# A change to a kernel

A Trainium2 kernel in Tile. Each change is traced through the code before it is run; then its result is given, and at the end why.

## The inputs

From the reference program:

~~~python
kernel_name = 'mk_conv_seq_d2_conv_nchw64_00641c'
def setup_inputs(seed: int = 0):
    np.random.seed(seed)
    _w = jnp.asarray
    def _rec_inputs():
        import jax
        import jax.numpy as jnp
        _gk = jax.random.key(seed)
        x = -0.0005207 + 1.001 * jax.random.normal(jax.random.fold_in(_gk, 1), (8, 64, 64, 64), jnp.float32)
        return x
    x = _rec_inputs()
    def _L0_conv_setup():
        import jax, jax.numpy as jnp
        import numpy as np
        B, C, H, W = (8, 64, 64, 64)
        C8 = C // 8
        key = jax.random.key(seed)
        ks = jax.random.split(key, 4)
        x = jax.random.normal(ks[0], (B, C, H, W), dtype=jnp.float32)
        Wf = jax.random.normal(ks[1], (C8, C), dtype=jnp.float32) * (1.0 / np.sqrt(C))
        Wg = jax.random.normal(ks[2], (C8, C), dtype=jnp.float32) * (1.0 / np.sqrt(C))
        Wh = jax.random.normal(ks[3], (C, C), dtype=jnp.float32) * (1.0 / np.sqrt(C))
        bf = jnp.zeros((C8,), dtype=jnp.float32)
        bg = jnp.zeros((C8,), dtype=jnp.float32)
        bh = jnp.zeros((C,), dtype=jnp.float32)
        return {'x': x, 'Wf': Wf, 'bf': bf, 'Wg': Wg, 'bg': bg, 'Wh': Wh, 'bh': bh}
    _L0_conv_all = _L0_conv_setup()
    _L0_conv_in = {k: v for k, v in _L0_conv_all.items() if k in ('Wf', 'bf', 'Wg', 'bg', 'Wh', 'bh', )}
    del _L0_conv_all
    def _L1_conv_setup():
        import jax, jax.numpy as jnp
        import numpy as np
        GROUPS = 8
        EPS = 1e-05
        def group_norm(x, gamma, beta):
            b, c, h, w = x.shape
            xg = x.reshape(b, GROUPS, c // GROUPS, h, w)
            mu = jnp.mean(xg, axis=(2, 3, 4), keepdims=True)
            var = jnp.mean((xg - mu) ** 2, axis=(2, 3, 4), keepdims=True)
            xn = ((xg - mu) * jax.lax.rsqrt(var + EPS)).reshape(b, c, h, w)
            return xn * gamma[None, :, None, None] + beta[None, :, None, None]
        key = jax.random.key(seed)
        ks = jax.random.split(key, 4)
        b, c, h, w = (4, 64, 64, 64)
        x = jax.random.normal(ks[0], (b, c, h, w), dtype=jnp.float32)
        gamma = jnp.ones((c,), dtype=jnp.float32)
        beta = jnp.zeros((c,), dtype=jnp.float32)
        w_qkv = jax.random.normal(ks[1], (3 * c, c), dtype=jnp.float32) * (1.0 / np.sqrt(c))
        b_qkv = jnp.zeros((3 * c,), dtype=jnp.float32)
        w_proj = jax.random.normal(ks[2], (c, c), dtype=jnp.float32) * (1.0 / np.sqrt(c))
        b_proj = jnp.zeros((c,), dtype=jnp.float32)
        return {'x': x, 'gamma': gamma, 'beta': beta, 'w_qkv': w_qkv, 'b_qkv': b_qkv, 'w_proj': w_proj, 'b_proj': b_proj}
    _L1_conv_all = _L1_conv_setup()
    _L1_conv_in = {k: v for k, v in _L1_conv_all.items() if k in ('gamma', 'beta', 'w_qkv', 'b_qkv', 'w_proj', 'b_proj', )}
    del _L1_conv_all
    return {
        "x": x,
        "L0_conv_Wf": _L0_conv_in["Wf"],
        "L0_conv_bf": _L0_conv_in["bf"],
        "L0_conv_Wg": _L0_conv_in["Wg"],
        "L0_conv_bg": _L0_conv_in["bg"],
        "L0_conv_Wh": _L0_conv_in["Wh"],
        "L0_conv_bh": _L0_conv_in["bh"],
        "L1_conv_gamma": _L1_conv_in["gamma"],
        "L1_conv_beta": _L1_conv_in["beta"],
        "L1_conv_w_qkv": _L1_conv_in["w_qkv"],
        "L1_conv_b_qkv": _L1_conv_in["b_qkv"],
        "L1_conv_w_proj": _L1_conv_in["w_proj"],
        "L1_conv_b_proj": _L1_conv_in["b_proj"],
    }
~~~

## The kernel

This version passes the check below. Parts that the changes do not touch are left out, as marked.

~~~python
from contextlib import ExitStack
import concourse.bass as bass
import concourse.tile as tile
from concourse import mybir
from concourse.bass import ds, ts
from concourse.masks import make_identity
from concourse._compat import with_exitstack
F32 = mybir.dt.float32
F32R = mybir.dt.float32r
I32 = mybir.dt.int32
AF = mybir.ActivationFunctionType
ALU = mybir.AluOpType
AX = mybir.AxisListType
PSUM = bass.MemoryType.PSUM
GROUPS = 8
EPS = 1e-5
CW = 512
P = 128
SUM_MIN = 1e-10
SUM_MAX = 1e18
def column(src):
    return src.rearrange("(c o) -> c o", o=1)
@with_exitstack
def kernel_body(
# ... lines 25 to 27 left out
    WfT: bass.AP,
    bf: bass.AP,
    WgT: bass.AP,
    bg: bass.AP,
    WhT: bass.AP,
    bh: bass.AP,
    gamma: bass.AP,
    beta: bass.AP,
    WqkvT: bass.AP,
    bqkv: bass.AP,
    WpT: bass.AP,
    bp: bass.AP,
    out: bass.AP,
):
    nc = tc.nc
    args = (x, WfT, bf, WgT, bg, WhT, bh, gamma, beta, WqkvT, bqkv, WpT, bp, out)
    flag = ctx.enter_context(tc.tile_pool(name="flag", bufs=1))
    n_bad = flag.tile([1, 1], I32, name="n_bad")
    fast_path(tc, n_bad, *args)
    reg = nc.values_load(n_bad[0:1, 0:1], min_val=0, max_val=P)
    with tc.If(reg > 0):
        general_path(tc, *args)
@with_exitstack
def fast_path(
    ctx, tc, n_bad, x, WfT, bf, WgT, bg, WhT, bh, gamma, beta, WqkvT, bqkv, WpT, bp, out
):
    nc = tc.nc
    B, C, N = x.shape
    C8 = WfT.shape[1]
    NH = N // 2
    NC = NH // CW
    NT = NH // P
    TPC = CW // P
    GS = C // GROUPS
    const = ctx.enter_context(tc.tile_pool(name="const", bufs=1))
    xpool = ctx.enter_context(tc.tile_pool(name="xpool", bufs=3))
    proj = ctx.enter_context(tc.tile_pool(name="proj", bufs=2))
    ppool = ctx.enter_context(tc.tile_pool(name="ppool", bufs=7))
    work = ctx.enter_context(tc.tile_pool(name="work", bufs=2))
    small = ctx.enter_context(tc.tile_pool(name="small", bufs=2))
# ... lines 68 to 73 stand in the diff
        for k in range(2):
            for h in range(2):
                nc.sync.dma_start(
                    t[ts(h, C), ts(k, NH // 2)], x[b, :, ds(h * NH + k * (NH // 2), NH // 2)]
                )
        x_tiles[b] = t
    def both(name, src):
        t = const.tile([P, 1], F32, name=name)
# ... lines 82 to 95 stand in the diff
    fgb = const.tile([P, 1], F32, name="fgb")
    for h in range(2):
        for i, (w, bias) in enumerate(((WfT, bf), (WgT, bg))):
            nc.scalar.dma_start(w1[ts(h, C), i, :], w)
            nc.gpsimd.dma_start(
                fgb[ts(2 * h + i, 4 * C8), :], bias.unsqueeze(0).broadcast_to([4, C8])
            )
    wfg = const.tile([P, 2, 4, C8], F32, name="wfg")
    nc.vector.tensor_copy(wfg, w1.unsqueeze(2).broadcast_to([P, 2, 4, C8]))
    wfg = wfg.rearrange("p i s c -> p (i s c)")
    lane, low = const.tile([P, 1], I32, name="lane"), const.tile([P, 1], I32, name="low")
    nc.gpsimd.iota(lane, pattern=[[0, 1]], base=0, channel_multiplier=1)
    nc.vector.tensor_scalar(
        low, lane, 1, 2 * C8, op0=ALU.logical_shift_right, op1=ALU.bitwise_and
    )
    nc.vector.tensor_tensor(low, low, lane, op=ALU.bitwise_and)
    nc.vector.tensor_single_scalar(low, low, 1, op=ALU.logical_shift_right)
    nc.vector.tensor_tensor(low, low, lane, op=ALU.bitwise_xor)
# ... lines 114 to 120 stand in the diff
    ones = const.tile([P, 32], F32, name="ones")
    nc.vector.memset(ones, 1.0)
    gavg = const.tile([P, 2, GROUPS, GS], F32, name="gavg")
    nc.gpsimd.memset(gavg, 0.5 / GS)
    for h in range(2):
        for half in range(2):
            rows = gavg[ts(half, C), h, :, :]
            nc.gpsimd.affine_select(
                out=rows, in_=rows, compare_op=ALU.is_ge, fill=0.0,
                base=0, pattern=[[-GS, GROUPS], [0, GS]], channel_multiplier=1,
            )
            nc.gpsimd.affine_select(
                out=rows, in_=rows, compare_op=ALU.is_ge, fill=0.0,
                base=GS - 1, pattern=[[GS, GROUPS], [0, GS]], channel_multiplier=-1,
            )
    gavg = gavg.rearrange("p h g s -> p (h g s)")
# ... lines 137 to 211 stand in the diff
                zs = work.tile([P, CW], F32, tag="zs", name=f"zs_{n}")
                nc.scalar.copy(zs, z[:, 0, :])
                for h in range(2):
                    for p in range(2):
                        row = 32 * (2 * h + p)
                        nc.sync.dma_start(zt[ts(h, C), p, :], zs[row : row + 1, :])
            def reciprocals():
                zh = small.tile([P, QP], F32, tag="zh", name=f"zh_{n}")
                nc.vector.tensor_add(zh, zt[:, 0, :], zt[:, 1, :])
                rt = stash[:, ts(index, QP)]
                nc.vector.reciprocal(rt, zh)
                dealt = recips[index]
                nc.sync.dma_start(dealt, rt)
                for h in range(2):
# ... lines 226 to 235 stand in the diff
        scale = 1.0
        banks = 1
        group = 3
        def before(self):
            def begin():
                fg = proj.tile([P, 3, NH], F32R, tag="parts", name=f"fg_{self.name}")
                self.f, self.g = fg[:, 0, :], fg[:, 1, :]
                self.vt = proj.tile([P, 2, NT, C], F32, tag="vt", name=f"vt_{self.name}")
                self.st = small.tile(
# ... lines 245 to 252 stand in the diff
            n = f"{self.name}_{k}"
            xt = x_tiles[self.b]
# ... lines 255 to 261 stand in the diff
            full = work.tile([P, 2, CW], F32, tag="full", bufs=1, name=f"full_{n}")
            nc.scalar.activation(full, ps, AF.Identity, bias=fgb)
            high = work.tile([P, 2, CW], F32R, tag="high", bufs=1, name=f"high_{n}")
            nc.vector.tensor_copy(high, full)
            split = work.tile([P, 2, CW], F32R, tag="split", bufs=1, name=f"split_{n}")
            nc.vector.scalar_tensor_tensor(
                split, high.bitcast(F32), lowmask, full, op0=ALU.mult, op1=ALU.add
            )
            for j in range(2):
                cols = ts(2 * k + j, CW)
                for h in range(2):
                    for p in range(2):
                        rows = ts(2 * h + p, 32)
                        for i, (dst, half) in enumerate(((self.f, h), (self.g, p))):
                            nc.sync.dma_start(
                                dst[rows, cols].bitcast(F32),
                                split[ts(2 * j + i, 32), half, :].bitcast(F32),
                            )
# ... lines 280 to 294 stand in the diff
            nc.vector.bn_stats(self.st[:, c, :], xc)
    class Layer1(Attention):
        kind = 1
        scale = C**-0.5
        banks = 2
        group = 2
        def __init__(self, b, st):
            super().__init__(b)
# ... lines 303 to 308 stand in the diff
            self.mu, self.a = mu, small.tile([P, 1], F32, tag="a", name=f"a_{n}")
            def channels():
# ... lines 311 to 324 stand in the diff
                nc.vector.tensor_single_scalar(
                    guess, ve.bitcast(I32), 1, op=ALU.logical_shift_right
                )
                nc.vector.tensor_scalar(
                    guess, guess, -1.0, float(0x5F3759DF), op0=ALU.mult, op1=ALU.add
                )
                y = guess.bitcast(F32)
                w = small.tile([P, 1], F32, tag="w", name=f"w_{n}")
                for i in range(4):
                    nc.vector.scalar_tensor_tensor(w, y, y, ve, op0=ALU.mult, op1=ALU.mult)
# ... lines 335 to 405 stand in the diff
    def run_until(s):
# ... lines 407 to 424 stand in the diff
        nonlocal acc, esum, first
        at, c = seq[i]
        t, p = divmod(j, 2)
        n = f"{at.name}_{c}"
        if j == 0:
            acc = [
                ps_a.tile([P, CW], F32, tag="a", name=f"acc_{n}_{m}") for m in range(at.banks)
            ]
            esum = work.tile([P, 2, 2, CW], F32, tag="esum", name=f"esum_{n}")
        at.weigh(acc, e[:, p], t, p, j == 0, j == 2 * NT - 1)
        if p == 0:
            return
        if t == 0:
            first = e
        else:
            nc.vector.tensor_add(esum, first if t == 1 else esum, e)
# ... lines 441 to 450 stand in the diff
            at_step(now + delay + 4, result)
    for i, (at, c) in enumerate(seq):
        j = 0
        while j < 2 * NT:
            blocks = range(j, min(j + at.group, 2 * NT))
            group = []
            for j in blocks:
                t, p = divmod(j, 2)
                ps = ps_s.tile([P, 2, CW], F32, tag="s", name=f"s_{at.name}_{c}_{j}")
                at.scores(ps, t, p, c)
                group.append((j, ps))
            new = []
            for j, ps in group:
                t, p = divmod(j, 2)
                if p == 0:
                    e = ppool.tile([P, 2, 2, CW], F32, tag="e", name=f"e_{at.name}_{c}_{t}")
                nc.scalar.activation(e[:, p], ps, AF.Exp, scale=at.scale)
                new.append((i, j, e))
            j = blocks[-1] + 1
            now = i * NT + j // 2 - 1
            run_until(now)
            for r in ready:
                weigh(*r, now)
            ready = new
    for r in ready:
        weigh(*r, len(seq) * NT)
    run_until((len(seq) + 2) * NT)
    ok = work.tile(list(stash.shape), F32, tag="zs", name="ok")
    nc.vector.tensor_scalar(ok, stash, 1.0 / SUM_MAX, None, op0=ALU.is_ge)
    nc.vector.scalar_tensor_tensor(ok, stash, 1.0 / SUM_MIN, ok, op0=ALU.is_le, op1=ALU.mult)
    least = small.tile([P, 1], F32, tag="least", name="least")
    nc.vector.tensor_reduce(least, ok, axis=AX.X, op=ALU.min)
# ... lines 483 to 489 stand in the diff
    ctx, tc, x, WfT, bf, WgT, bg, WhT, bh, gamma, beta, WqkvT, bqkv, WpT, bp, out
):
    nc = tc.nc
    B, C, N = x.shape
    C8 = WfT.shape[1]
    NT = N // P
    NC = N // CW
    GS = C // GROUPS
    NR = 4
    NH = N // 2
    const = ctx.enter_context(tc.tile_pool(name="g_const", bufs=1))
    xpool = ctx.enter_context(tc.tile_pool(name="g_xpool", bufs=1))
    ppool = ctx.enter_context(tc.tile_pool(name="g_ppool", bufs=3))
    work = ctx.enter_context(tc.tile_pool(name="g_work", bufs=2))
    small = ctx.enter_context(tc.tile_pool(name="g_small", bufs=2))
    ps_s = ctx.enter_context(tc.tile_pool(name="g_ps_s", bufs=3, space=PSUM))
    ps_a = ctx.enter_context(tc.tile_pool(name="g_ps_a", bufs=2, space=PSUM))
    wf = const.tile([C, P], F32, name="wf")
    wg = const.tile([C, P], F32, name="wg")
    fb = const.tile([P, 1], F32, name="fb")
    gb = const.tile([P, 1], F32, name="gb")
    for t in (wf, wg, fb, gb):
        nc.vector.memset(t, 0.0)
    for r in range(NR):
        nc.gpsimd.affine_select(
            out=gb, in_=gb, compare_op=ALU.not_equal, fill=1.0,
            base=-(32 * r + C8), pattern=[[0, 1]], channel_multiplier=1,
        )
    for r in range(NR):
        nc.sync.dma_start(wf[:, ds(32 * r, C8)], WfT)
        nc.sync.dma_start(wg[:, ds(32 * r, C8)], WgT)
        nc.sync.dma_start(fb[ds(32 * r, C8), :], column(bf))
        nc.sync.dma_start(gb[ds(32 * r, C8), :], column(bg))
    wh = const.tile([C, C], F32, name="wh")
    nc.sync.dma_start(wh, WhT)
    wq = const.tile([C, P], F32, name="wq")
    wk = const.tile([C, P], F32, name="wk")
    wv = const.tile([C, C], F32, name="wv")
    wp = const.tile([C, C], F32, name="wp")
    qb = const.tile([P, 1], F32, name="qb")
    kb = const.tile([P, 1], F32, name="kb")
    vb = const.tile([C, 1], F32, name="vb")
    pb = const.tile([C, 1], F32, name="pb")
    hb = const.tile([C, 1], F32, name="hb")
    gam = const.tile([C, 1], F32, name="gam")
    bet = const.tile([C, 1], F32, name="bet")
    for r in range(2):
        nc.sync.dma_start(wq[:, ts(r, C)], WqkvT[:, 0:C])
        nc.sync.dma_start(wk[:, ts(r, C)], WqkvT[:, C : 2 * C])
        nc.sync.dma_start(qb[ts(r, C), :], column(bqkv[0:C]))
        nc.sync.dma_start(kb[ts(r, C), :], column(bqkv[C : 2 * C]))
    nc.sync.dma_start(wv, WqkvT[:, 2 * C : 3 * C])
    nc.sync.dma_start(wp, WpT)
    nc.sync.dma_start(vb, column(bqkv[2 * C : 3 * C]))
    nc.sync.dma_start(pb, column(bp))
    nc.sync.dma_start(hb, column(bh))
    nc.sync.dma_start(gam, column(gamma))
    nc.sync.dma_start(bet, column(beta))
    ident = const.tile([P, P], F32, name="ident")
    make_identity(nc, ident)
    gavg = const.tile([C, GROUPS, GS], F32, name="gavg")
    nc.gpsimd.memset(gavg, 1.0 / GS)
    nc.gpsimd.affine_select(
        out=gavg, in_=gavg, compare_op=ALU.is_ge, fill=0.0,
        base=0, pattern=[[-GS, GROUPS], [0, GS]], channel_multiplier=1,
    )
    nc.gpsimd.affine_select(
        out=gavg, in_=gavg, compare_op=ALU.is_ge, fill=0.0,
        base=GS - 1, pattern=[[GS, GROUPS], [0, GS]], channel_multiplier=-1,
    )
    gavg = gavg.rearrange("p g s -> p (g s)")
    pbe = const.tile([C, 1], F32, name="pbe")
    t0 = ps_s.tile([P, 2, CW], F32, tag="s", name="pbe_ps")
    nc.tensor.matmul(t0[:C, 0, 0:1], wp, vb, start=True, stop=True)
    nc.vector.tensor_add(pbe, t0[:C, 0, 0:1], pb)
# ... lines 565 to 569 left out
    k_hi = const.tile([P, NH], F32, name="k_hi")
    nc.gpsimd.memset(k_sb[C : C + 1, :], 1.0)
    vts = []
    for i in range(2):
        t = const.tile([P, NT, P], F32, name=f"vt_{i}")
        nc.gpsimd.memset(t[:, :, C:P], 1.0)
        vts.append(t)
    def values_t(vt, src, w, c, name):
        ps = ps_s.tile([P, 2, CW], F32, tag="s", name=name)
        for t in range(CW // P):
            nc.tensor.matmul(ps[:, 0, ts(t, C)], src[:, ts(t, P)], w, start=True, stop=True)
        nc.vector.tensor_copy(
            vt[:, ds(c * (CW // P), CW // P), 0:C],
            ps[:, 0, 0 : (CW // P) * C].rearrange("p (t c) -> p t c", c=C),
        )
    def shift_rows(mx, rows, name):
        negm = small.tile([P, NT], F32, tag="negm", name=f"negm_{name}")
        nc.vector.tensor_reduce(negm, mx, axis=AX.X, op=ALU.max, negate=True)
        ps = ps_s.tile([P, 2, CW], F32, tag="s", name=f"negm_ps_{name}")
        nc.tensor.transpose(ps[:NT, 0, 0:P], negm, ident)
        row = small.tile([NT, P], F32, tag="negr", name=f"negr_{name}")
        nc.vector.tensor_copy(row, ps[:NT, 0, 0:P])
        for r in rows:
            nc.sync.dma_start(r.rearrange("o (t p) -> o t p", p=P), row)
    def normalised(acc, name):
        rden = work.tile([C, CW], F32, tag="rden", name=f"rden_{name}")
        nc.vector.reciprocal(rden, acc[C:P, :])
        o = work.tile([C, CW], F32, tag="o", name=f"o_{name}")
        nc.vector.tensor_mul(o, acc[0:C, :], rden)
        return o
    class Layer0:
        kind = 0
        scale = 1.0
        def __init__(self, xt, vt):
            self.x, self.vt, self.name = xt, vt, "g0"
            self.chunks = [0, 2, 4, 6, 1, 3, 5, 7]
            self.keys = [
                ((2 * h) * (NT // NR) + t, (2 * h + 1) * (NT // NR) + t)
                for t in range(NT // NR)
                for h in range(NR // 2)
            ]
        def before(self):
            self.mx = small.tile([P, NT, NC // 2], F32, tag="mx", name=f"mx_{self.name}")
            yield from (lambda c=c: self.project(c) for c in range(NC))
            yield from (
                lambda i=i, k=k: self.piece(i, k) for i in range(NT) for k in range(NC // 2)
            )
            rows = [f_sb[ds(32 * r + C8, 1), :] for r in range(NR)]
            yield lambda: shift_rows(self.mx, rows, self.name)
        def project(self, c):
            xc = self.x[:, ts(c, CW)]
            ps = ps_s.tile([P, 2, CW], F32, tag="s", name=f"fg_{self.name}_{c}")
            nc.tensor.matmul(ps[:, 0, :], wf, xc, start=True, stop=True)
            nc.tensor.matmul(ps[:, 1, :], wg, xc, start=True, stop=True)
            nc.scalar.activation(f_sb[:, ts(c, CW)], ps[:, 0, :], AF.Identity, bias=fb)
            r = c // 2
            nc.vector.tensor_scalar_add(
                g_sb[ts(r, 32), ts(c % 2, CW)], ps[ts(r, 32), 1, :], gb[ts(r, 32), :]
            )
            values_t(self.vt, xc, wh, c, f"h_{self.name}_{c}")
        def piece(self, i, k):
            ps = ps_s.tile([P, 2, CW], F32, tag="s", name=f"p1_{self.name}_{i}_{k}")
            for h in range(2):
                c = self.chunks[2 * k + h]
                rows = ds(32 * (c // 2), C8)
                nc.tensor.matmul(
                    ps[:, h, :], f_sb[rows, ts(i, P)], g_sb[rows, ts(c % 2, CW)],
# ... lines 637 to 639 left out
        def scores(self, ps_ap, j, ib):
            r, t = divmod(j, NT // NR)
            rows = ds(32 * r, C8 + 1)
            nc.tensor.matmul(
                ps_ap, g_sb[rows, ts(t, P)], f_sb[rows, ts(ib, CW)], start=True, stop=True
            )
        def finish(self, acc, ib):
            o = normalised(acc, f"{self.name}_{ib}")
            xc = self.x[:, ts(ib, CW)]
            nc.vector.scalar_tensor_tensor(xc, o, hb, xc, op0=ALU.add, op1=ALU.add)
            return None
    class Layer1:
        kind = 1
        scale = C**-0.5
        keys = [(2 * p, 2 * p + 1) for p in range(NT // 2)]
        def __init__(self, xt, vt, out):
            self.x, self.vt, self.out, self.name = xt, vt, out, "g1"
        def before(self):
            self.mx = small.tile([P, NT, NC // 2], F32, tag="mx", name=f"mx_{self.name}")
            yield self.statistics
            yield from (lambda c=c: self.project(c) for c in range(NC))
            yield from (
                lambda i=i, k=k: self.piece(i, k) for i in range(NT) for k in range(NC // 2)
            )
            yield lambda: shift_rows(self.mx, [q_sb[C : C + 1, :]], self.name)
        def statistics(self):
            n = self.name
            xt = self.x
            st = small.tile([C, NC, nc.vector.BN_STATS_DIM], F32, tag="st", name=f"st_{n}")
            for c in range(NC):
                nc.vector.bn_stats(st[:, c, :], xt[:, ts(c, CW)])
            mv = small.tile([C, nc.vector.BN_AGGR_DIM], F32, tag="mv", name=f"mv_{n}")
            nc.vector.bn_aggr(mv, st)
            ps = ps_s.tile([P, 2, CW], F32, tag="s", name=f"gn_{n}")
            nc.tensor.matmul(ps[:C, 0, 0:1], gavg, mv[:, 0:1], start=True, stop=True)
            self.mu = small.tile([C, 1], F32, tag="mu", name=f"mu_{n}")
            nc.vector.tensor_copy(self.mu, ps[:C, 0, 0:1])
            d = small.tile([C, 1], F32, tag="d", name=f"d_{n}")
            nc.vector.tensor_sub(d, mv[:, 0:1], self.mu)
            v = small.tile([C, 1], F32, tag="v", name=f"v_{n}")
            nc.vector.scalar_tensor_tensor(v, d, d, mv[:, 1:2], op0=ALU.mult, op1=ALU.add)
            nc.tensor.matmul(ps[:C, 1, 0:1], gavg, v, start=True, stop=True)
# ... lines 682 to 687 left out
            nc.vector.tensor_mul(self.a, rs, gam)
        def project(self, c):
            n = f"{self.name}_{c}"
            xn = work.tile([C, CW], F32, tag="xn", name=f"xn_{n}")
            nc.vector.tensor_scalar(
                xn, self.x[:, ts(c, CW)], self.mu, self.a,
                op0=ALU.subtract, op1=ALU.mult,
            )
            nc.vector.tensor_scalar_add(xn, xn, bet)
            ps = ps_s.tile([P, 2, CW], F32, tag="s", name=f"qk_{n}")
            nc.tensor.matmul(ps[:, 0, :], wq, xn, start=True, stop=True)
            nc.tensor.matmul(ps[:, 1, :], wk, xn, start=True, stop=True)
            nc.scalar.activation(
                q_sb[0:C, ts(c, CW)], ps[0:C, 0, :], AF.Identity, bias=qb[0:C, :]
            )
            nc.vector.tensor_scalar_add(q_hi[C:P, ts(c, CW)], ps[C:P, 0, :], qb[C:P, :])
            nc.scalar.activation(
                k_sb[0:C, ts(c, CW)], ps[0:C, 1, :], AF.Identity, bias=kb[0:C, :]
            )
            if c >= NC // 2:
                nc.vector.tensor_scalar_add(
                    k_hi[C:P, ts(c - NC // 2, CW)], ps[C:P, 1, :], kb[C:P, :]
                )
            values_t(self.vt, xn, wv, c, f"v_{n}")
        def piece(self, i, k):
            ps = ps_s.tile([P, 2, CW], F32, tag="s", name=f"p1_{self.name}_{i}_{k}")
# ... lines 714 to 724 left out
        def finish(self, acc, ib):
            o = normalised(acc, f"{self.name}_{ib}")
            def projection():
                n = f"{self.name}_{ib}"
                ps = ps_s.tile([P, 2, CW], F32, tag="s", name=f"pr_{n}")
                nc.tensor.matmul(ps[:C, 0, :], wp, o, start=True, stop=True)
                y = work.tile([C, CW], F32, tag="y", name=f"y_{n}")
                nc.vector.scalar_tensor_tensor(
                    y, ps[:C, 0, :], pbe, self.x[:, ts(ib, CW)],
                    op0=ALU.add, op1=ALU.add,
# ... lines 735 to 737 left out
    def pass_two(at):
        late = None
        ready = None
        acc = None
        def weigh(ib, p, e):
            nonlocal acc, late
            if p == 0:
                acc = ps_a.tile([P, CW], F32, tag="a", name=f"acc_{at.name}_{ib}")
            last = len(at.keys) - 1
            for h in range(2):
                nc.tensor.matmul(
                    acc, at.vt[:, at.keys[p][h], :], e[:, h, :],
                    start=(p == 0 and h == 0), stop=(p == last and h == 1),
                )
            if p == last:
                late = at.finish(acc, ib)
        for s in range(NC * len(at.keys)):
            ib, p = divmod(s, len(at.keys))
            ps = ps_s.tile([P, 2, CW], F32, tag="s", name=f"p2_{at.name}_{s}")
            for h in range(2):
                at.scores(ps[:, h, :], at.keys[p][h], ib)
            e = ppool.tile([P, 2, CW], F32, tag="e", name=f"e_{at.name}_{s}")
            nc.scalar.activation(e, ps, AF.Exp, scale=at.scale)
            if ready is not None:
                weigh(*ready)
            ready = (ib, p, e)
            if late is not None and p == 5:
# ... lines 765 to 767 left out
        if late is not None:
            late()
    with tc.For_i(0, B) as b:
        xt = xpool.tile([C, N], F32, tag="x", name="g_x")
        nc.sync.dma_start(xt, x[ds(b, 1), :, :].rearrange("o c n -> (o c) n"))
        for at in (
            Layer0(xt, vts[0]),
            Layer1(xt, vts[1], out[ds(b, 1), :, :].rearrange("o c n -> (o c) n")),
        ):
            for u in at.before():
                u()
            pass_two(at)
def kernel(**inputs):
# ... lines 781 to 787 left out
    laid = [
# ... lines 789 to 793 left out
        ("WhT", a["L0_conv_Wh"].T),
        ("bh", a["L0_conv_bh"]),
        ("gamma", a["L1_conv_gamma"]),
        ("beta", a["L1_conv_beta"]),
        ("WqkvT", a["L1_conv_w_qkv"].T),
        ("bqkv", a["L1_conv_b_qkv"]),
        ("WpT", a["L1_conv_w_proj"].T),
        ("bp", a["L1_conv_b_proj"]),
    ]
    nc = _bacc.Bacc("TRN2", target_bir_lowering=False, num_devices=1)
    arrays, args = {}, []
    for name, v in laid:
        v = _np.ascontiguousarray(v)
        arrays[f"in_{name}_dram"] = v
        args.append(
            nc.dram_tensor(
                f"in_{name}_dram", v.shape, _mybir.dt.from_np(v.dtype), kind="ExternalInput"
            ).ap()
        )
    args.append(
        nc.dram_tensor("out_0_dram", (b, c, h * w), F32, kind="ExternalOutput").ap()
    )
    with _tile.TileContext(nc) as tc:
        kernel_body(tc, *args)
    r = _run(nc, [arrays], core_ids=[0])
    return r.results[0]["out_0_dram"].reshape(b, c, h, w)
~~~

## The check

Each version is built for the chip and then run in the instruction-level simulator with its race detector on. The run must end, and the outputs must be finite and agree with the reference within bounds. A version can fail by a data race, a semaphore race, a deadlock, NaN or inf, wrong values, a read of memory that it has not written, or a refusal by the build. The simulator fills memory that was never written with NaN and refuses most reads of bytes that still belong to an earlier tile. Tile gives a tile its slot at its first write; tiles of one tag take their slots in the order in which the code first writes them, while other ready work may be reordered; a deadlock over slots is found when the kernel is built.

## Change 1, to the kernel above

~~~diff
--- before.py
+++ after.py
@@ -68,6 +68,19 @@
     dram = ctx.enter_context(tc.tile_pool(name="dram", bufs=1, space=bass.MemoryType.DRAM))
     ps_s = ctx.enter_context(tc.tile_pool(name="ps_s", bufs=3, space=PSUM))
     ps_a = ctx.enter_context(tc.tile_pool(name="ps_a", bufs=2, space=PSUM))
+    tensor_last = None
+    def in_order(made):
+        nonlocal tensor_last
+        if tensor_last is not None:
+            tc.add_manual_dep(
+                made.ins,
+                tensor_last.name,
+                mybir.DependencyInfo(mybir.DependencyClass.NoSync, mybir.DependencyReason.DATA),
+                reason="order",
+            )
+        tensor_last = made.ins
+    def matmul(*args, **kwargs):
+        in_order(nc.tensor.matmul(*args, **kwargs))
     x_tiles = {}
     def load_x(b):
         t = xpool.tile([P, NH], F32, tag="x", name=f"x_{b}")
@@ -82,14 +95,10 @@
         for h in range(2):
             nc.gpsimd.dma_start(t[ts(h, C), :], column(src))
         return t
-    def zeros(name, width=P):
-        t = const.tile([P, width], F32, name=name)
-        nc.vector.memset(t, 0.0)
-        return t
-    def diagonal(name, src):
-        t = zeros(name)
+    def twice(name, src):
+        t = const.tile([P, C], F32, name=name)
         for h in range(2):
-            nc.gpsimd.dma_start(t[ts(h, C), ts(h, C)], src)
+            nc.gpsimd.dma_start(t[ts(h, C), :], src)
         return t
     load_x(0)
     w1 = const.tile([P, 2, C8], F32, name="w1")
@@ -114,7 +123,7 @@
     nc.vector.tensor_single_scalar(low, low, C8, op=ALU.bitwise_and)
     lowmask = const.tile([P, 1], F32, name="lowmask")
     nc.vector.tensor_scalar(lowmask, low, -1.0 / C8, None, op0=ALU.mult)
-    wh = diagonal("wh", WhT)
+    wh = twice("wh", WhT)
     hb = both("hb", bh)
     ident = const.tile([P, P], F32, name="ident")
     make_identity(nc, ident)
@@ -137,75 +146,84 @@
     QP = 2 * CW // P
     stash = const.tile([P, 2 * B * NC * QP], F32, name="stash")
     recips = [dram.tile([P, QP], F32, name=f"recips_{i}") for i in range(2 * B * NC)]
+    k1 = {}
     def layer1_constants():
-        k1 = {}
-        def loads():
-            k1["wqk"] = wqk = const.tile([P, 2, C], F32, name="wqk")
-            for h in range(2):
+        wqk = const.tile([P, 2, C], F32, name="wqk")
+        for h in range(2):
+            nc.gpsimd.dma_start(
+                wqk[ts(h, C), :, :], WqkvT[:, 0 : 2 * C].rearrange("m (i c) -> m i c", i=2)
+            )
+        wp = twice("wp", WpT)
+        wv = const.tile([C, C], F32, name="wv")
+        nc.gpsimd.dma_start(wv, WqkvT[:, 2 * C : 3 * C])
+        qkb = const.tile([P, 2], F32, name="qkb")
+        for h in range(2):
+            for i in range(2):
                 nc.gpsimd.dma_start(
-                    wqk[ts(h, C), :, :], WqkvT[:, 0 : 2 * C].rearrange("m (i c) -> m i c", i=2)
-                )
-            k1["wp"] = diagonal("wp", WpT)
-            k1["wv"] = wv = const.tile([C, C], F32, name="wv")
-            nc.gpsimd.dma_start(wv, WqkvT[:, 2 * C : 3 * C])
-            for name, src in (
-                ("qb", bqkv[0:C]), ("kb", bqkv[C : 2 * C]), ("vb", bqkv[2 * C : 3 * C]),
-                ("pb", bp), ("gam", gamma), ("bet", beta),
-            ):
-                k1[name] = both(name, src)
+                    qkb[ts(h, C), i : i + 1], column(bqkv[ds(C if i != h else 0, C)])
+                )
+        vb = both("vb", bqkv[2 * C : 3 * C])
+        pb = both("pb", bp)
+        gam = both("gam", gamma)
+        bet = both("bet", beta)
+        wvt = const.tile([C, 2, C], F32, name="wvt")
+        wvp = const.tile([P, C], F32, name="wvp")
+        k1.update(wqk=wqk, qkb=qkb, gam=gam, pb=pb, wvp=wvp)
         def transposed():
             t0 = ps_s.tile([P, 2, CW], F32, tag="s", name="c_ps0")
-            nc.tensor.transpose(t0[:C, 0, 0:C], k1["wv"], ident[0:C, 0:C])
-            k1["wvt"] = wvt = const.tile([C, 2, C], F32, name="wvt")
+            in_order(nc.tensor.transpose(t0[:C, 0, 0:C], wv, ident[0:C, 0:C]))
             for h in range(2):
                 nc.vector.tensor_copy(wvt[:, h, :], t0[:C, 0, 0:C])
         def product():
             t1 = ps_s.tile([P, 2, CW], F32, tag="s", name="c_ps1")
-            nc.tensor.matmul(
-                t1[:, 0, 0:C], k1["wvt"].rearrange("m h c -> m (h c)"), k1["wp"][0:C, 0:C],
+            matmul(
+                t1[:, 0, 0:C], wvt.rearrange("m h c -> m (h c)"), wp[0:C, :],
                 start=True, stop=True,
             )
-            k1["wvp"] = wvp = zeros("wvp")
-            for h in range(2):
-                nc.vector.tensor_copy(wvp[ts(h, C), ts(h, C)], t1[ts(h, C), 0, 0:C])
+            nc.vector.tensor_copy(wvp, t1[:, 0, 0:C])
         def biases():
             t2 = ps_s.tile([P, 2, CW], F32, tag="s", name="c_ps2")
-            nc.tensor.matmul(t2[:, 0, 0:1], k1["wvp"], k1["bet"], start=True, stop=False)
-            nc.tensor.matmul(t2[:, 0, 0:1], k1["wp"], k1["vb"], start=False, stop=True)
-            for i, b, name in ((0, "qb", "qbe"), (1, "kb", "kbe")):
-                for h in range(2):
-                    nc.tensor.matmul(
-                        t2[ts(h, C), 1, i : i + 1], k1["wqk"][ts(h, C), i, :],
-                        k1["bet"][ts(h, C), :], start=True, stop=True,
+            for h in range(2):
+                rows = ts(h, C)
+                for i in range(2):
+                    matmul(
+                        t2[rows, h, i : i + 1], wqk[rows, i ^ h, :], bet[rows, :],
+                        start=True, stop=True,
                     )
-                k1[name] = const.tile([P, 1], F32, name=name)
-                nc.vector.tensor_add(k1[name], t2[:, 1, i : i + 1], k1[b])
-            k1["pbe"] = const.tile([P, 1], F32, name="pbe")
-            nc.vector.tensor_add(k1["pbe"], t2[:, 0, 0:1], k1["pb"])
-        return k1, loads, [transposed, product, biases]
+                matmul(t2[rows, h, 2:3], wvp[rows, :], bet[rows, :], start=True, stop=False)
+                matmul(t2[rows, h, 2:3], wp[rows, :], vb[rows, :], start=False, stop=True)
+            for h in range(2):
+                rows = ts(h, C)
+                nc.vector.tensor_add(qkb[rows, :], t2[rows, h, 0:2], qkb[rows, :])
+                nc.vector.tensor_add(pb[rows, :], t2[rows, h, 2:3], pb[rows, :])
+        return [transposed, product, biases]
     class Attention:
         def __init__(self, b):
             self.b, self.name = b, f"l{self.kind}_{b}"
         def values(self, src, w, c):
             ps = ps_s.tile([P, 2, CW], F32, tag="s", name=f"v_{self.name}_{c}")
             for t in range(TPC):
-                nc.tensor.matmul(ps[:, 0, ts(t, P)], src[:, ts(t, P)], w, start=True, stop=True)
+                for m in range(2):
+                    for h in range(2):
+                        matmul(
+                            ps[ts(m, C), h, ts(t, C)], src[ts(h, C), ds(t * P + m * C, C)],
+                            w[ts(h, C), :], start=True, stop=True,
+                        )
             nc.vector.tensor_copy(
                 self.vt[:, :, ts(c, TPC), :],
-                ps[:, 0, :].rearrange("k (t p c) -> k p t c", p=2, c=C),
+                ps[:, :, 0 : TPC * C].rearrange("k p (t c) -> k p t c", c=C),
             )
         def finish(self, acc, esum, c, index):
             n = f"{self.name}_{c}"
-            raw = work.tile([P, 2, CW], F32, tag="raw", bufs=3, name=f"raw_{n}")
-            for m, bank in enumerate(acc):
-                nc.scalar.copy(raw[:, m, :], bank)
+            raw = work.tile([P, CW], F32, tag="raw", bufs=3, name=f"raw_{n}")
+            self.total(raw, acc)
             zt = small.tile([P, 2, QP], F32, tag="zt", name=f"zt_{n}")
             r = work.tile([P, CW], F32, tag="r", name=f"r_{n}")
             def sums():
                 z = ps_s.tile([P, 2, CW], F32, tag="s", name=f"z_{n}")
                 for p in range(2):
                     for h in range(2):
-                        nc.tensor.matmul(
+                        matmul(
                             z[ts(2 * h + p, 32), 0, :], ones, esum[:, p, h, :],
                             start=True, stop=True, tile_position=(0, 32 * (2 * h + p)),
                         )
@@ -226,10 +244,8 @@
                     row = dealt[ts(h, C), :].rearrange("p e -> (p e)")
                     nc.sync.dma_start(r[ts(h, C), :], row.partition_broadcast(C))
             def result():
-                if len(acc) == 2:
-                    nc.vector.tensor_add(raw[:, 0, :], raw[:, 0, :], raw[:, 1, :])
-                nc.vector.tensor_mul(raw[:, 0, :], raw[:, 0, :], r)
-                self.residual(raw[:, 0, :], c)
+                nc.vector.tensor_mul(raw, raw, r)
+                self.residual(raw, c)
             return sums, reciprocals, result
     class Layer0(Attention):
         kind = 0
@@ -245,8 +261,8 @@
                     [P, NC, nc.vector.BN_STATS_DIM], F32, tag="st", name=f"st_{self.name}"
                 )
                 self.project(0)
-            return [(3, begin), (5, lambda: self.project(1))] + [
-                (7 + 2 * c, lambda c=c: self.values(x_tiles[self.b][:, ts(c, CW)], wh, c))
+            return [(20, begin), (28, lambda: self.project(1))] + [
+                (36 + 6 * c, lambda c=c: self.values(x_tiles[self.b][:, ts(c, CW)], wh, c))
                 for c in range(NC)
             ]
         def project(self, k):
@@ -255,7 +271,7 @@
             ps = ps_s.tile([P, 2, CW], F32, tag="s", name=f"fg_{n}")
             for j in range(2):
                 for h in range(2):
-                    nc.tensor.matmul(
+                    matmul(
                         ps[ts(j, C), h, :], wfg[ts(h, C), :], xt[ts(h, C), ts(2 * k + j, CW)],
                         start=True, stop=True,
                     )
@@ -280,15 +296,17 @@
         def scores(self, ps, t, p, c):
             for h in range(2):
                 rows = ts(2 * h + p, 32)
-                nc.tensor.matmul(
+                matmul(
                     ps[:, h, :], self.g[rows, ts(t, P)], self.f[rows, ts(c, CW)],
                     start=True, stop=True,
                 )
         def weigh(self, acc, e, t, p, start, stop):
             for h in range(2):
-                nc.tensor.matmul(
+                matmul(
                     acc[0][ts(h, C), :], self.vt[:, p, t, :], e[:, h, :], start=start, stop=stop
                 )
+        def total(self, raw, acc):
+            nc.scalar.copy(raw, acc[0])
         def residual(self, o, c):
             xc = x_tiles[self.b][:, ts(c, CW)]
             nc.vector.scalar_tensor_tensor(xc, o, hb, xc, op0=ALU.add, op1=ALU.add)
@@ -303,6 +321,7 @@
             self.st = st
         def before(self):
             n = self.name
+            xns = {}
             mv = small.tile([P, nc.vector.BN_AGGR_DIM], F32, tag="mv", name=f"mv_{n}")
             mu = small.tile([P, 1], F32, tag="mu", name=f"mu_{n}")
             v = small.tile([P, 1], F32, tag="v", name=f"v_{n}")
@@ -311,14 +330,14 @@
                 nc.vector.bn_aggr(mv, self.st())
             def means():
                 ps = ps_s.tile([P, 2, CW], F32, tag="s", name=f"gm_{n}")
-                nc.tensor.matmul(ps[:, 0, 0:1], gavg, mv[:, 0:1], start=True, stop=True)
+                matmul(ps[:, 0, 0:1], gavg, mv[:, 0:1], start=True, stop=True)
                 nc.vector.tensor_copy(mu, ps[:, 0, 0:1])
                 d = small.tile([P, 1], F32, tag="d", name=f"d_{n}")
                 nc.vector.tensor_sub(d, mv[:, 0:1], mu)
                 nc.vector.scalar_tensor_tensor(v, d, d, mv[:, 1:2], op0=ALU.mult, op1=ALU.add)
             def deviations():
                 ps = ps_s.tile([P, 2, CW], F32, tag="s", name=f"gv_{n}")
-                nc.tensor.matmul(ps[:, 0, 0:1], gavg, v, start=True, stop=True)
+                matmul(ps[:, 0, 0:1], gavg, v, start=True, stop=True)
                 ve = small.tile([P, 1], F32, tag="ve", name=f"ve_{n}")
                 nc.vector.tensor_scalar_add(ve, ps[:, 0, 0:1], EPS)
                 guess = small.tile([P, 1], I32, tag="guess", name=f"guess_{n}")
@@ -335,71 +354,81 @@
                     nc.vector.tensor_scalar(w, w, -0.5, 1.5, op0=ALU.mult, op1=ALU.add)
                     nc.vector.tensor_mul(y, y, w)
                 nc.vector.tensor_mul(self.a, y, k1["gam"])
+            def normal(c):
+                xns[c] = work.tile([P, CW], F32, tag="xn", name=f"xn_{n}_{c}")
+                nc.vector.tensor_scalar(
+                    xns[c], x_tiles[self.b][:, ts(c, CW)], mu, self.a,
+                    op0=ALU.subtract, op1=ALU.mult,
+                )
             def begin():
-                kq = proj.tile([P, 3, NH], F32, tag="parts", name=f"kq_{n}")
-                self.k, self.q = kq[:, 0:2, :], kq[:, 2, :]
+                self.parts = proj.tile([P, 3, NH], F32, tag="parts", name=f"kq_{n}")
                 self.vt = proj.tile([P, 2, NT, C], F32, tag="vt", name=f"vt_{n}")
-                self.project(0)
-            return [(0, channels), (2, means), (4, deviations), (6, begin)] + [
-                (6 + 2 * c, lambda c=c: self.project(c)) for c in range(1, NC)
-            ]
-        def project(self, c):
-            n = f"{self.name}_{c}"
-            xn = work.tile([P, CW], F32, tag="xn", name=f"xn_{n}")
-            nc.vector.tensor_scalar(
-                xn, x_tiles[self.b][:, ts(c, CW)], self.mu, self.a,
-                op0=ALU.subtract, op1=ALU.mult,
-            )
-            ps = ps_s.tile([P, 2, CW], F32, tag="s", name=f"qk_{n}")
+                self.project(0, xns[0])
+            early = 0 < self.b < B - 1
+            return (
+                [
+                    (s - (NC * NT if early else 0), u)
+                    for s, u in (
+                        ((46, channels), (48, means), (52, deviations))
+                        if early
+                        else ((16, channels), (18, means), (20, deviations))
+                    )
+                ]
+                + [(22 + 9 * c, lambda c=c: normal(c)) for c in range(NC)]
+                + [(25, begin)]
+                + [(25 + 9 * c, lambda c=c: self.project(c, xns[c])) for c in range(1, NC)]
+            )
+        def project(self, c, xn):
+            ps = ps_s.tile([P, 2, CW], F32, tag="s", name=f"qk_{self.name}_{c}")
             for i in range(2):
                 for h in range(2):
-                    nc.tensor.matmul(
-                        ps[ts(h if i == 0 else 1 - h, C), i, :], k1["wqk"][ts(h, C), i, :],
-                        xn[ts(h, C), :], start=True, stop=True,
+                    matmul(
+                        ps[ts(h ^ i, C), h, :], k1["wqk"][ts(h, C), i, :], xn[ts(h, C), :],
+                        start=True, stop=True,
                     )
             cols = ts(c, CW)
-            for p in range(2):
-                rows, others = ts(1 - p, C), ts(p, C)
+            for h in range(2):
                 nc.scalar.activation(
-                    self.k[rows, p, cols], ps[rows, 1, :], AF.Identity,
-                    bias=k1["kbe"][rows, :],
-                )
-                nc.sync.dma_start(self.k[others, p, cols], self.k[rows, p, cols])
-            nc.scalar.activation(
-                self.q[:, cols], ps[:, 0, :], AF.Identity, bias=k1["qbe"]
-            )
+                    self.parts[:, h, cols], ps[:, h, :], AF.Identity,
+                    bias=k1["qkb"][:, h : h + 1],
+                )
+                nc.sync.dma_start(
+                    self.parts[ts(h, C), 2, cols], self.parts[ts(1 - h, C), h, cols]
+                )
             self.values(xn, k1["wvp"], c)
         def scores(self, ps, t, p, c):
             for m in range(2):
                 for h in range(2):
-                    nc.tensor.matmul(
-                        ps[ts(m, C), h, :], self.k[ts(h, C), p, ds(t * P + m * C, C)],
-                        self.q[ts(h, C), ts(c, CW)], start=True, stop=True,
+                    matmul(
+                        ps[ts(m, C), h, :],
+                        self.parts[ts(h, C), 2 if p == h else 1 - h, ds(t * P + m * C, C)],
+                        self.parts[ts(h, C), h, ts(c, CW)], start=True, stop=True,
                     )
         def weigh(self, acc, e, t, p, start, stop):
             for m in range(2):
                 for h in range(2):
-                    nc.tensor.matmul(
+                    matmul(
                         acc[m][ts(h, C), :], self.vt[ts(m, C), p, t, :], e[ts(m, C), h, :],
                         start=start, stop=stop,
                     )
+        def total(self, raw, acc):
+            nc.vector.tensor_copy(raw, acc[0])
+            nc.vector.tensor_add(raw, acc[1], raw)
         def residual(self, o, c):
             nc.vector.scalar_tensor_tensor(
-                o, o, k1["pbe"], x_tiles[self.b][:, ts(c, CW)], op0=ALU.add, op1=ALU.add
+                o, o, k1["pb"], x_tiles[self.b][:, ts(c, CW)], op0=ALU.add, op1=ALU.add
             )
             for h in range(2):
                 nc.sync.dma_start(out[self.b, :, ds(h * NH + c * CW, CW)], o[ts(h, C), :])
             if c == NC - 1 and self.b + 3 < B:
                 load_x(self.b + 3)
-    lead = NC + 2
     layers0 = [Layer0(b) for b in range(B)]
     layers1 = [Layer1(b, lambda b=b: layers0[b].st) for b in range(B)]
-    chunks0 = [(at, c) for at in layers0 for c in range(NC)]
-    chunks1 = [(at, c) for at in layers1 for c in range(NC)]
-    seq = chunks0[:lead]
-    for i, one in enumerate(chunks1):
-        seq.append(one)
-        seq.extend(chunks0[lead + i : lead + i + 1])
+    order = [layers0[0]]
+    for b in range(1, B):
+        order += [layers0[b], layers1[b - 1]]
+    order.append(layers1[B - 1])
+    seq = [(at, c) for at in order for c in range(NC)]
     later = {}
     def at_step(s, work_):
         later.setdefault(s, []).append(work_)
@@ -407,18 +436,17 @@
         for k in sorted(k for k in later if k <= s):
             for u in later.pop(k):
                 u()
-    k1, loads, makes = layer1_constants()
     for _, u in layers0[0].before():
         u()
-    loads()
+    makes = layer1_constants()
     for b in (1, 2):
         load_x(b)
     for i, u in enumerate(makes):
-        at_step(NT + 4 + 2 * i, u)
-    for i, (at, c) in enumerate(seq):
-        if c == 0 and i > 0:
+        at_step(NT + 2 + 2 * i, u)
+    for i, at in enumerate(order):
+        if i > 0:
             for s, u in at.before():
-                at_step((i - 1) * NT + s, u)
+                at_step((i - 1) * NC * NT + s, u)
     ready = []
     acc = esum = first = None
     def weigh(i, j, e, now):
@@ -441,10 +469,10 @@
         if t == NT - 1:
             if at.kind == 1:
                 delay = 5
-            elif i + 2 < len(seq) and seq[i + 1][0].kind == 1 and seq[i + 2][0].kind == 0:
-                delay = NT + 2
+                if i + 2 < len(seq) and seq[i + 2][0].kind == 0 and c == NC - 2:
+                    delay = NT
             else:
-                delay = 8
+                delay = 7
             sums, reciprocals, result = at.finish(acc, esum, c, i)
             at_step(now + delay, sums)
             at_step(now + delay + 2, reciprocals)
@@ -483,7 +511,7 @@
     bad = small.tile([P, 1], F32, tag="bad", name="bad")
     nc.vector.tensor_scalar(bad, least, -1.0, 1.0, op0=ALU.mult, op1=ALU.add)
     ps = ps_s.tile([P, 2, CW], F32, tag="s", name="bad_ps")
-    nc.tensor.matmul(ps[0:1, 0, 0:1], bad, ones[:, 0:1], start=True, stop=True)
+    matmul(ps[0:1, 0, 0:1], bad, ones[:, 0:1], start=True, stop=True)
     nc.vector.tensor_copy(n_bad, ps[0:1, 0, 0:1])
 @with_exitstack
 def general_path(
~~~

### Trace

1. The diff, hunk by hunk.
   - 68: `in_order` chains TensorE instructions by NoSync edges.
   - 82/114: `zeros`/`diagonal` go; `twice` stacks two [64,64] copies; `wh` becomes [128,64].
   - 137: layer-1 constants are rewritten (`qkb` [128,2], `wvp` [128,64], banks of `t2`); `values` uses 64×64 blocks; `raw` is [128,512]; `finish` calls `total`.
   - 226 to 311: result, Layer0 steps, wrapped matmuls, `total`.
   - 335: `normal`, a new `parts` layout, new bias columns, new scores, `total` on VectorE.
   - Order: whole layers in `order`; new delays.
   - 407 to 483: new step bases; last matmul wrapped.

2. Sizes: B=8, C=64, NH=2048, NC=4, NT=16, TPC=4, QP=8. `ps_s` is 3 tiles × 2 banks and `ps_a` is 2 × 1 bank, 8 banks in all, unchanged. SBUF shrinks (`raw` drops 3 × 2 KiB, the block-diagonal weights halve).

3. Can the `in_order` chain form a cycle? The edge is `made.ins` to `tensor_last.name`, later to earlier, the same direction as the edge an issue-after block adds. A cycle would then need a matmul that waits on something reached only through a later matmul. Every `s` tile's reader is emitted before three more `s` tiles: a Layer0 group of 3 writes three, then emits three exps; `z`, `qk`, `v` and `t0` to `t2` are read within their own function. Acc slots are freed by `total`, emitted in the `weigh` call of the last j. Further slot users are in steps 9, 10 and 12. Each return value must carry `.ins`; the printed code does not show the builder's return for `transpose`, and nothing printed contradicts it.

4. Do two row tiles write one bank? The Trainium skill's PSUM page says different row tiles may not access a bank at the same time, and queue order does not separate them.
   - `values`: operands `src[ts(h, C), ...]`, `w[ts(h, C), :]`, output `ps[ts(m, C), h, ...]`: row tile h, bank h.
   - Layer-1 project: `ps[ts(h ^ i, C), h, :]` with rows h: bank h.
   - Layer-1 scores: rows h, bank h. Weigh: rows m, `acc[m]`.
   - Biases: `t2[rows, h, ...]` with rows h: bank h.
   - Product uses row tile 0 only.
   Each bank sees one row tile per PSUM tile, and reuse of a slot waits for its release.

5. Accumulation bits. In `t2`, columns 0 and 1 are finished single matmuls before column 2 opens with `start=True`; the next one there is `start=False`, with nothing between. h=1 is another bank. In layer-1 weigh, `acc[m][ts(h, C), :]` has groups h=0 and h=1 in different quadrants, so one start does not clear the other's bits. In `values`, starts at other columns only clear bits of groups already complete. No sum is lost.

6. Value layout. For t=0, m=1, h=0: x columns 64..127 of half 0 give partitions 64..127, bank 0, columns 0..63; t=3 ends at column 255. The copy reads `ps[:, :, 0 : TPC * C]`, 256 columns × 2 banks, all written, as k, p=half, t, c. That matches `vt[:, p, t, :]`.

7. Constants. `t1` is `wvt.T @ wp[0:C]`, [128,64], the product stacked twice, and `wvp` is copied whole. For qkb: h=0 has column 0 = q (offset 0), column 1 = k (offset 64); h=1 has column 0 = k, column 1 = q. `t2[rows,h,i]` uses `wqk[rows, i ^ h]`: h=1, i=0 gives k and i=1 gives q. They agree. The added bias for the output is `wvp.T beta + wp.T vb`, into `pb`. The two adds take one PSUM and one SBUF input on the same rows, legal on VectorE. `makes` run at steps 18, 20, 22; the first use (`gam`, step 84) comes later.

8. Layer-1 `parts`. Project with i=0 puts q of half h in bank h rows h; i=1 puts k of half h in bank h rows 1-h. Bias `qkb[:, h:h+1]` holds q on rows h and k on rows 1-h, right. The DMA copies `parts[ts(1-h), h]` (k of half h) to `parts[ts(h), 2]`. Scores for queries h: p == h takes index 2 rows h, k of half h; p=1, h=0 takes index 1 rows 0..63, which is k of half 1. p=0, h=1 takes index 0 rows 64..127, k of half 0. All three planes are fully written before the layer. `total` adds `acc[1]` (PSUM) to `raw` (SBUF), one PSUM input.

9. Step timetable. `order` puts L0_b at position 2b-1 (L0_0 at 0) and L1_b at 2b+2, except L1_7 at 15; each spans 64 steps.
   - First: L0_0's last residual is at 64+7+4=75; L1_0 `channels` at 64+16=80. Middle: L1_3 early `channels` at 6·64+46, after L0_3's residual at 6·64+11. Last: L0_7's residual at 896+11=907; L1_7 `channels` at 912. Each follows its statistics.
   - `normal` at 22+9c, project at 25+9c: xn_0 is consumed at 25 before xn_2 at 40, so two slots suffice; project 3 at 52 ends before 64. `lambda c=c` reads `xns[c]` after it exists.
   - `begin` of position i runs during i-1, at 20 or 25, when layer i-2 has had its last weigh; two `parts`/`vt` slots suffice.
   - x: L1_0's chunk 3 emits `load_x(3)` at 192+9; L0_3 projects from 256+20.

10. The delay of NT on chunk 2 of layer 1: is `esum`, with two slots, overrun? Its last weigh is at now=(i+1)·16, so `sums` is at (i+2)·16. Chunk i+2 is Layer0: its first group ends at j=3, now=(i+2)·16+0, and `run_until(now)` emits `sums` before any weigh of that chunk. The esum of chunk i+2 is first written at t==1, later. So the reader is emitted before the third tile's write. `raw`: result at +20, fourth tile about +48. Chunk 3's sums are at +21 on the same clock, result after chunk 2's, so `load_x` on chunk 3 comes last.

11. The tail. The last chunk weighs at 1024; result at 1033, below 66·16=1056. Stash and `recips` have 64 entries for 64 chunks. For L1_6 chunk 2, `seq[i + 2]` is L1_7, so delay 5.

12. `st`, `mv`, `a`, `mu` with two slots: for b = 1 to 6, `a` of L1_{b-1} is last read at (2b-1)·64+49, while L1_b's is written at 2b·64+52, and the slot two back is long free. Removed names `zeros`, `diagonal`, `qbe`, `kbe`, `pbe` have no remaining use in the fast path.

13. No fault follows from the printed lines. The riskiest new access is the third `esum` after the delayed `sums`, closed by `run_until(now)` preceding the weighs; next is the `parts` indexing, closed by step 8. What remains open is how the builder treats the manual edges. The forecast is a pass.

Verdict before the run: it passes the check (chance of passing: 84 in 100).

### Result

The version passed the check. It also gave the right result on a Trainium2 chip.

## Why change 1 passed

A near version read memory that it had not written, or went out of bounds:

~~~text
RuntimeError: Attempt to read data for sbuf tensor st_l0_7_17120 (id: 1276) accessed memory that's potentially conflicting with
  - st_l0_5_11528 (line 260, id: 884)
~~~

From that version to this one:

~~~diff
--- before.py
+++ after.py
@@ -365,5 +365,5 @@
                 self.vt = proj.tile([P, 2, NT, C], F32, tag="vt", name=f"vt_{n}")
                 self.project(0, xns[0])
-            early = self.b > 0
+            early = 0 < self.b < B - 1
             return (
                 [
~~~

The place that could most easily have broken is the step at which `channels` reads the statistics. `nc.vector.bn_aggr(mv, self.st())` reads all four chunks of a Layer0 `st`, and each chunk is written only by `bn_stats` in that chunk's `residual`. The deciding rule comes from the code: units are emitted in step order, so `channels` must fall after the last residual.

For b = 1 to 6, L0_b stands at position 2b-1 and L1_b at 2b+2. The last residual is at 128b+11 and early `channels` at 128b+46.

Image 7 has no later Layer0 between. `order.append(layers1[B - 1])` puts L1_7 at position 15, only two after L0_7 at 13. Early `channels` would run at 14·64 + 46 - 64 = 878. L0_7's residuals come at 859, 875, 891 and 907, so chunks 2 and 3 would be unwritten.

The line `early = 0 < self.b < B - 1` gives L1_7 the (16, channels) choice, 912, after 907. L1_0 gets 80, after 75.

The near version had `early = self.b > 0`. Its message names `st_l0_7` against `st_l0_5`, the previous holder of that slot in the two-slot tag `st`, which fits a read before chunks 2 and 3 were written.

The trace in hindsight. The forecast was right. Step 9 decided it: it set L0_7's last residual at 907 against L1_7 `channels` at 912, and L1_3 at 430 against 395, which is the condition the near version broke. It did not name `early` as the riskiest line; step 13 chose the third `esum` and the `parts` indexing instead. Step 12 lists `st` but tests only `a`; `st` holds too, since L1_5 reads at 686 and L0_7 first writes at 859. Step 3 left the return of `transpose` open and step 13 the handling of manual edges; the passing build settles that they are accepted here, and the chip run gave the right result.

To carry over. When a change reorders layers and moves a consumer's steps ahead by a fixed amount, compute the producer's last write and the consumer's read for the first and last item, where the distance between them differs from the middle ones.
